# A change to a kernel

A Trainium2 kernel in raw Bass. Each change is traced through the code before it is run; then its result is given, and at the end why.

## The inputs

The reference program's inputs, by name, type and shape:

~~~text
x: float32 [8, 64, 64, 96]
L0_conv_in_proj_w: float32 [384, 96]
L0_conv_conv_w: float32 [192, 1, 3, 3]
L0_conv_conv_b: float32 [192]
L0_conv_x_proj_w: float32 [4, 38, 192]
L0_conv_dt_proj_w: float32 [4, 192, 6]
L0_conv_dt_proj_b: float32 [4, 192]
L0_conv_A_logs: float32 [768, 16]
L0_conv_Ds: float32 [768]
L0_conv_ln_g: float32 [192]
L0_conv_ln_b: float32 [192]
L0_conv_out_proj_w: float32 [96, 192]
L1_conv_W1: float32 [384, 96]
L1_conv_b1: float32 [384]
L1_conv_W2: float32 [96, 384]
L1_conv_b2: float32 [96]
L1_conv_coef: float32 [384, 3]
~~~

## The kernel

This version passes the check below. Parts that the changes do not touch are left out, as marked.

~~~python
from contextlib import ExitStack
import numpy as np
import concourse.bass as bass
from concourse import mybir
ALU = mybir.AluOpType
ACT = mybir.ActivationFunctionType
AX = mybir.AxisListType
F32 = mybir.dt.float32
F32R = mybir.dt.float32r
NB = 8
HW = 64
L = HW * HW
C = 96
# ... lines 14 to 18 left out
PADW = HW + 2
# ... lines 20 to 23 left out
HC2 = C // 2
def namer(nc, ctx, prefix):
    def sem(name):
        return ctx.enter_context(nc.semaphore(f"{prefix}_{name}"))
# ... lines 28 to 39 left out
def pre_phase(nc, ctx, T, S):
    sem = namer(nc, ctx, "pre")
# ... lines 42 to 47 left out
    xc = [T(f"xc{i}", [C, PADW, PADW]) for i in range(2)]
# ... lines 49 to 82 left out
    def gate_job(b, half, q, r):
        return NJOB * b + 8 + 6 * q + 2 + 2 * half + r
# ... lines 85 to 87 left out
    def sync(e):
        for t, n in ((win, "winT"), (cwr, "cwr"), (cb, "cb"), (cww, "cww"), (gmat, "gmat")):
            e.dma_start(t[:], S[n]).then_inc(weights_in, 16)
        def load(b):
            if b >= 2:
                e.wait_ge(split_made, b - 1)
            e.dma_start(xt[b % 2][:], S["xT"][b]).then_inc(x_in[b % 2], 16)
        def store(i, name, b, half, q):
            e.dma_start(S[name][b, half, :, q * 1024:(q + 1) * 1024], xs[:, i % NX, :]).then_inc(stored[i % NX], 16)
# ... lines 97 to 99 left out
        load(0)
        load(1)
        for b in range(NB):
            for q in range(4):
# ... lines 104 to 107 left out
                for half in range(2):
                    e.wait_ge(job_out, gate_job(b, half, q, 1) + 1)
                    store(gate_slot(b, half, q), "sz", b, half, q)
                if q == 1 and b + 2 < NB:
                    load(b + 2)
        store_wide(NB - 1, 3)
        for x in range(NX):
            e.wait_ge(stored[x], 16 * len(range(x, 16 * NB, NX)))
    def tensor(e):
# ... lines 117 to 119 left out
        def bank(job):
            if job >= NBANK:
                e.wait_ge(job_out, job - NBANK + 1)
            return ps[job % NBANK][0:C, :]
        def project(b, job, col, h0):
            o = bank(job)
            split_product(e, o, [w[:, col:col + C] for w in wins],
                          [x[:, h0 + 1:h0 + 9, 1:HW + 1] for x in xp[b % 2]]).then_inc(job_done)
        def conv(b, job, h0):
            o = bank(job)
            for t in range(9):
                i = split_product(e, o, [w[:, t, :] for w in wtap],
                                  [v[:, h0 + t // 3:h0 + t // 3 + 8, t % 3:t % 3 + HW] for v in xp[b % 2]], t == 0, t == 8)
# ... lines 133 to 136 left out
        for b in range(NB):
            e.wait_ge(split_made, b + 1)
            for r in range(8):
                project(b, NJOB * b + r, C, r * 8)
            for q in range(4):
                for r in range(2):
                    conv(b, conv_job(b, q, r), q * 16 + r * 8)
                for half in range(2):
                    for r in range(2):
                        project(b, gate_job(b, half, q, r), ND + half * C, q * 16 + r * 8)
                if q == 0 and b + 1 < NB:
                    group(b + 1)
    def vector(e):
        def stats(b):
# ... lines 151 to 158 left out
            e.scalar_tensor_tensor(mv[:, 1:2], mv[:, 0:1], mv[:, 0:1], mv[:, 1:2], ALU.mult, ALU.add).then_inc(stat_step)
# ... lines 160 to 165 left out
        def wide(b, q):
            i = wide_slot(b, q)
            acc = xs[:, i % NX, :].rearrange("p (h w) -> p h w", w=HW)
# ... lines 169 to 171 left out
            for t in range(9):
                v = xc[b % 2][:, q * 16 + t // 3:q * 16 + t // 3 + 16, t % 3:t % 3 + HW]
                if t == 0:
                    e.tensor_scalar(acc, v, cww[:, 0:1], None, ALU.mult).then_inc(tap_done)
                else:
                    e.wait_ge(tap_done, n + t)
                    e.scalar_tensor_tensor(acc, v, cww[:, t:t + 1], acc, ALU.mult, ALU.add).then_inc(tap_done)
# ... lines 179 to 191 left out
        for b in range(NB):
            for q in range(4):
                wide(b, q)
                if q == 0 and b + 1 < NB:
                    stats(b + 1)
    def scalar(e):
# ... lines 198 to 214 left out
        for b in range(NB):
            for r in range(8):
# ... lines 217 to 220 left out
                e.copy(xc[b % 2][:, r * 8 + 1:r * 8 + 9, 1:HW + 1],
                       ps[job % NBANK][0:C, :].rearrange("p (h w) -> p h w", w=HW)).then_inc(job_out)
            for q in range(4):
# ... lines 224 to 232 left out
                for half in range(2):
                    i = gate_slot(b, half, q)
                    slot_free(e, i)
                    for r in range(2):
                        job = gate_job(b, half, q, r)
                        e.wait_ge(job_done, job + 1)
                        e.activation(xs[:, i % NX, r * 512:(r + 1) * 512], ps[job % NBANK][0:C, :], ACT.Silu).then_inc(job_out)
                if q == 0 and b + 1 < NB:
                    rstd(b + 1)
                if q == 1 and b + 1 < NB:
                    normalise(b + 1)
        wide_silu(NB - 1, 3)
    def pool(e):
        for t in (xp[0][0], xp[0][1], xc[0], xp[1][0], xp[1][1], xc[1]):
            a = t[:].bitcast(F32) if t.dtype == F32R else t[:]
            for v in (a[:, 0, :], a[:, PADW - 1, :], a[:, 1:HW + 1, 0:1], a[:, 1:HW + 1, HW + 1:PADW]):
                e.memset(v, 0.0).then_inc(pads_set)
        e.wait_ge(pads_set, 24)
        for b in range(NB):
            v = xt[b % 2][:].rearrange("p (h w) -> p h w", w=HW)
            hi, lo = (t[:, 1:HW + 1, 1:HW + 1] for t in xp[b % 2])
# ... lines 254 to 256 left out
            e.tensor_copy(hi, v).then_inc(hi_made)
            e.wait_ge(hi_made, b + 1)
            e.tensor_tensor(lo, v, hi, ALU.subtract).then_inc(split_made)
    run_block(nc, sync, tensor, vector, scalar, pool)
def scan_phase(nc, ctx, T, S):
    sem = namer(nc, ctx, "scan")
# ... lines 263 to 286 left out
    psum = S["psumall"]
# ... lines 288 to 295 left out
    steps = [(b, k, ci, half) for b in range(NB) for k in range(NK) for ci in range(NCH) for half in range(2)]
# ... lines 297 to 301 left out
    ve_set = sem("ve_set")
# ... lines 303 to 328 left out
    def view(k, h, t0, n):
        if k % 2 == 0:
            return u[:, h, t0:t0 + n]
        return u[:, h, :].rearrange("p (h w) -> p w h", w=HW)[:, t0 // HW:(t0 + n) // HW, :]
    def shaped(ap, k):
        return ap if k % 2 == 0 else ap.rearrange("p (w h) -> p w h", h=HW)
# ... lines 335 to 349 left out
    def cell(un):
        b, k, ci, half, m, g, j = place(un)
        return (half * NJ + j) * NG + g
# ... lines 353 to 361 left out
    order = [("x", 0), ("dt", 0), ("dt", 1)] + [("rep", 0, i) for i in range(5)]
# ... lines 363 to 372 left out
    def sync(e):
        for t, n in consts:
            e.dma_start(t, S[n]).then_inc(consts_in, 16)
        def load_u(b):
# ... lines 377 to 379 left out
            for h in range(2):
                e.dma_start(u[:, h, :], S["xa"][b, h]).then_inc(u_in, 16)
        def spread_out(m):
# ... lines 383 to 387 left out
            e.dma_start(S["dl"][m % 2], dl).then_inc(dl_out, 16)
            e.wait_ge(dlu_made, m + 1)
            e.dma_start(S["dlu"][m % 2], dlu[:]).then_inc(dlu_out, 16)
        def spread_in(m):
            e.wait_ge(dlu_out, 16 * (m + 1))
            for j in range(NJ):
# ... lines 394 to 396 left out
                e.dma_start(dur[:, slot(m, j), :],
                            S["dlu"][m % 2, 32 * j:32 * j + 32, :].unsqueeze(1).to_broadcast([32, 4, TC])).then_inc(
                                dur_in[slot(m, j)], 16)
            e.wait_ge(dl_out, 16 * (m + 1))
            for j in range(NJ):
                if m >= 2:
                    e.wait_ge(exp_done, unit_of(m - 2, GB, j) + 1)
                e.dma_start(dlr[:, slot(m, j), :],
                            S["dl"][m % 2, 32 * j:32 * j + 32, :].unsqueeze(1).to_broadcast([32, 4, TC])).then_inc(
                                dlr_in[slot(m, j)], 16)
        def store_y(m):
            b, k, ci, half = steps[m]
            t0 = t_of(k, ci)
            e.wait_ge(y_copied, m + 1)
            e.dma_start(S["yk"][b, k, half, :, t0:t0 + TC], yt[:]).then_inc(y_stored, 16)
# ... lines 412 to 432 left out
    def tensor(e):
        def project(c, sub):
            b, k, ci, _ = steps[2 * c]
# ... lines 436 to 445 left out
        def delta(m):
            b, k, ci, half = steps[m]
            e.wait_ge(*held["dt", m])
            e.wait_ge(sx_copied, m // 2 + 1)
            for sub in range(2):
                r = e.matmul(stage[0:C, sub * 512:(sub + 1) * 512], dtw[C:C + NR, k * ND + half * C:k * ND + (half + 1) * C],
# ... lines 452 to 482 left out
        e.wait_ge(ve_set, 3)
        project(0, 0)
        project(0, 1)
# ... lines 486 to 490 left out
        for un in range(NUNIT + 12):
# ... lines 492 to 496 left out
            if n % 2 == 0:
                if x < 3 and n and n < NSTEP:
                    rep(c - 1, x + 2)
                if x in (4, 7) and c < NCHUNK:
                    project(c, x // 7)
# ... lines 502 to 508 left out
    def vector(e):
# ... lines 510 to 512 left out
        def delta(m):
            b, k, ci, half = steps[m]
            kk = k * 2 + half
# ... lines 516 to 519 left out
            e.scalar_tensor_tensor(dl, stage[0:C, :], dtb[:, kk:kk + 1], dlu[:], ALU.add, ALU.max).then_inc(dl_made)
# ... lines 521 to 525 left out
        def scan(un):
            b, k, ci, half, m, g, j = place(un)
# ... lines 528 to 543 left out
            e.tensor_tensor_scan(H[:, un % NH, ::step], decay[:, ::step], drive[:, ::step], init,
                                 ALU.mult, ALU.add).then_inc(scan_done)
        e.wait_ge(consts_in, NCONST)
        e.tensor_copy(selb[:], selbf).then_inc(ve_set)
        e.memset(c20[:], 20.0).then_inc(ve_set)
        e.tensor_scalar(ndtb[:], dtb[:], -1.0, 20.0, ALU.mult, ALU.add).then_inc(ve_set)
# ... lines 550 to 565 left out
    def scalar(e):
        def project(c):
# ... lines 568 to 570 left out
            e.copy(dts, stage[C:C + NR, :])
            e.copy(sx[:, c % 2, :], stage[0:C, :]).then_inc(sx_copied)
        def delta(m):
            b, k, ci, half = steps[m]
            kk = k * 2 + half
# ... lines 576 to 583 left out
        def rep(c, i):
            e.wait_ge(rep_done, rep_index(c, i) + 1)
            if i < NG:
                if c:
                    e.wait_ge(hc_done, unit_of(2 * c - 1, i, NJ - 1) + 1)
                else:
                    e.wait_ge(ve_set, 1)
                e.copy(crep[:, i, :], stage).then_inc(rep_out)
            else:
                if c:
                    e.wait_ge(pool_mul_done, 3 * 2 * c)
                e.copy(brep[:], stage).then_inc(rep_out)
        def exp(un):
            if un >= NUNIT:
                return
            b, k, ci, half, m, g, j = place(un)
            ae = ((k * 2 + half) * NJ + j) * NG + g
# ... lines 601 to 610 left out
        def carry(un):
# ... lines 612 to 614 left out
            e.copy(car[:, cc:cc + 1], H[:, un % NH, last:last + 1]).then_inc(carried)
        def copy_y(m):
# ... lines 617 to 619 left out
            e.copy(yt[:], yps[0:C, :]).then_inc(y_copied)
# ... lines 621 to 625 left out
        e.wait_ge(ve_set, 3)
        project(0)
# ... lines 628 to 633 left out
        for un in range(NUNIT + 12):
# ... lines 635 to 639 left out
            if n % 2 == 0:
                if 1 <= x <= 3 and n and n < NSTEP:
                    rep(c - 1, x + 1)
                if x == 8 and c < NCHUNK:
                    project(c)
# ... lines 645 to 653 left out
    def pool(e):
        def delta(m):
            b, k, ci, half = steps[m]
            e.wait_ge(dl_made, m + 1)
            e.wait_ge(u_in, 32 * (b + 1))
            e.tensor_tensor(shaped(dlu[:], k), shaped(dl, k), view(k, half, t_of(k, ci), TC), ALU.mult).then_inc(dlu_made)
# ... lines 660 to 665 left out
        def weigh(un):
            b, k, ci, half, m, g, j = place(un)
# ... lines 668 to 689 left out
def post_phase(nc, ctx, T, S):
    sem = namer(nc, ctx, "post")
    jm = T("jm", [C, C])
# ... lines 693 to 715 stand in the diff
    xu = [T(f"xu{i}", [128, 2, 512], F32R) for i in range(2)]
    hs = T("hs", [128, 2, 3, 512])
    s12 = T("s12", [128, 2, 128])
    cm = T("cm", [128, 8])
    w1s = [T(f"w1s{i}", [128, 2, HID], F32R) for i in range(2)]
    w1f = T("w1f", [128, HID])
# ... lines 722 to 745 stand in the diff
    pool_added = sem("pool_added")
    meaned = sem("meaned")
    squared = sem("squared")
# ... lines 749 to 752 left out
    gated = sem("gated")
    projected = sem("projected")
    x_squared = sem("x_squared")
    reduced = sem("reduced")
# ... lines 757 to 762 left out
    side_ve = sem("side_bank_read_ve")
    side_ac = sem("side_bank_read_ac")
    up_done = sem("up_done")
# ... lines 766 to 770 left out
    down_w_done = sem("down_w_done")
    down_h_done = sem("down_h_done")
    main_ve = sem("main_bank_read_ve")
    main_ac = sem("main_bank_read_ac")
    banks = {}
    def number(jobs, first, count, tally):
        held = []
        for key, reader in jobs:
            tally[reader] = tally.get(reader, 0) + 1
            n = len(held)
            held.append((reader, tally[reader]))
# ... lines 782 to 787 stand in the diff
                    yield ("var", b, t - 1), side_ac
                if t < 8:
                    yield ("mean", b, t), side_ve
            for n in range(16):
                yield ("project", b, n), side_ve
            for n in range(3):
                yield ("stat", b, n), side_ve
    def main_jobs():
        for b in range(NB):
            for n in range(12):
                yield ("up", b, n), main_ac if n % 2 else main_ve
            for q in range(32 + BACKLAG):
                if q < 32:
                    yield ("wide", b, q), main_ve
                if q >= BACKLAG:
                    yield ("back", b, q - BACKLAG), main_ve
# ... lines 804 to 814 stand in the diff
        return banks[key][0]
    def count(key):
        return banks[key][2]
    def take(e, key):
        o, held, _ = banks[key]
        if held:
            e.wait_ge(*held)
        return o
    terms = [(h, k, part) for k in (2, 0, 1, 3) for part in range(4) for h in range(2)]
    def adder(n):
        h, k, _ = terms[n]
        return pool_added if h and k else ve_added
    add_count = {}
    tally = {}
    for b in range(NB):
        for n in range(len(terms)):
# ... lines 831 to 846 stand in the diff
        lo, hi = half(b)
# ... lines 848 to 867 stand in the diff
        for t, n in consts:
            e.dma_start(t, S[n]).then_inc(consts_in, 16)
        def gather(b):
            nr = NRING if b == 0 else 2
            def load(n):
# ... lines 873 to 900 stand in the diff
                        e.wait_ge(gated, 8 * b + t - 1)
                    for h in range(2):
                        e.dma_start(sz[:, t % 2, h, :], S["sz"][b, h, :, t * 512:(t + 1) * 512]).then_inc(z_in[t % 2], 16)
                yield
# ... lines 905 to 914 stand in the diff
    def tensor(e):
# ... lines 916 to 926 stand in the diff
                    q = t - 1
                    o = take(e, ("var", b, q))
                    e.wait_ge(squared, 8 * b + q + 1)
# ... lines 930 to 932 left out
                if t < 8:
                    o = take(e, ("mean", b, t))
                    e.wait_ge(ve_added, add_count[b, 30])
                    e.wait_ge(pool_added, add_count[b, 31])
# ... lines 937 to 940 left out
            yv = y[0:C, :, :].rearrange("p a (h w) -> p a w h", w=HW)
            e.wait_ge(gated, 8 * (b + 1))
            for n in range(16):
# ... lines 944 to 950 stand in the diff
                yield
            o = take(e, ("stat", b, 0))
            e.wait_ge(reduced, 4 * (b + 1))
            e.wait_ge(ve_set, 2)
            for i in range(2):
                r = e.matmul(o[:, i:i + 1], s12[lo:hi, i, :], one[lo:hi, 0:1], start=True, stop=True)
            r.then_inc(stat1)
            o = take(e, ("stat", b, 1))
            e.wait_ge(side_ve, count(("stat", b, 0)))
# ... lines 960 to 963 left out
            o = take(e, ("stat", b, 2))
# ... lines 965 to 969 left out
        def resample(b):
            p = b % 2
            lo, hi = half(b)
            e.wait_ge(side_ve, count(("project", b, 15)))
            for n in range(12):
# ... lines 975 to 981 stand in the diff
                if t < 32:
                    o = take(e, ("wide", b, t))
                    if t == 0:
                        e.wait_ge(main_ve, count(("up", b, 10)))
                        e.wait_ge(main_ac, count(("up", b, 11)))
                        e.wait_ge(pool_set, 2)
                    for i in range(4):
                        for at in (0, 64):
                            r = e.matmul(o[at:at + 64, i * 128:(i + 1) * 128], t1v[at:at + 64, :, 4 * t + i], ut[at:at + 64, :],
                                         start=True, stop=True)
                    r.then_inc(wide_done)
                if t >= BACKLAG:
# ... lines 994 to 1003 stand in the diff
                    q = t - UPLAG
                    for i in range(3):
                        o = take(e, ("hidden", b, q, i))
                        e.wait_ge(main_ve, count(("wide", b, q)))
                        e.wait_ge(cm_step, 7 * b + 5)
# ... lines 1009 to 1029 stand in the diff
        e.memset(eps[:], 1e-5).then_inc(ve_set)
# ... lines 1031 to 1048 stand in the diff
                        w = w.rearrange("p (w h) -> p w h", h=HW)
                    else:
                        v = y[0:C, h, part * 1024:(part + 1) * 1024]
                    e.wait_ge(term_in[ring(b, n)], term_count(b, n))
                    if n >= 2:
                        e.wait_ge(adder(n - 2), add_count[b, n - 2])
                    if k:
                        e.tensor_tensor(v, v, w, ALU.add).then_inc(ve_added)
                    else:
                        e.scalar_tensor_tensor(v, w, dsum[:, h:h + 1], v, ALU.mult, ALU.add).then_inc(ve_added)
                yield
            for t in range(10):
# ... lines 1061 to 1067 left out
                if t < 8:
                    e.wait_ge(meaned, 8 * b + t + 1)
                    for h in range(2):
                        v = y[0:C, h, t * 512:(t + 1) * 512]
                        r = e.tensor_tensor(v, v, bank(("mean", b, t))[0:C, :], ALU.subtract)
                    r.then_inc(side_ve)
# ... lines 1074 to 1082 stand in the diff
                yield
            e.wait_ge(side_ve, count(("project", b, 15)))
            e.wait_ge(pool_set, 2)
# ... lines 1086 to 1097 stand in the diff
            if b:
                e.wait_ge(stat3, b)
            e.tensor_copy(cm[:, 0:2], bank(("stat", b, 0))[:, 0:2]).then_inc(side_ve)
            e.wait_ge(stat2, b + 1)
            e.tensor_copy(cm[:, 2:4], bank(("stat", b, 1))[:, 0:2]).then_inc(side_ve)
            e.wait_ge(side_ve, count(("stat", b, 1)))
# ... lines 1104 to 1118 left out
            if b >= 2:
                e.wait_ge(main_ve, count(("hidden", b - 2, 31, 2)))
            e.tensor_tensor(b1p[:, p, :], bank(("stat", b, 2))[:, 0:3], b1[:], ALU.add).then_inc(side_ve)
            e.wait_ge(side_ve, count(("stat", b, 2)))
            e.tensor_tensor(b1a[:, p, :], b1p[:, p, :], co[:, :, 2], ALU.mult).then_inc(cm_step)
            e.wait_ge(cm_step, 7 * b + 6)
            e.tensor_tensor(b1a[:, p, :], b1a[:, p, :], co[:, :, 1], ALU.add).then_inc(cm_step)
            yield
        def resample(b):
            p = b % 2
            lo, hi = half(b)
            for n in range(12):
                if n % 2 == 0:
                    e.wait_ge(up_done, 12 * b + n + 1)
                    if b:
                        e.wait_ge(down_h_done, 12 * b)
                    e.tensor_copy(t1[:, n * 512:(n + 1) * 512], bank(("up", b, n))[:]).then_inc(main_ve)
                yield
            for t in range(32 + BACKLAG):
                if t < 32:
                    e.wait_ge(hi_made, 32 * b + t + 1)
                    e.tensor_tensor(xu[1][:, t % 2, :], bank(("wide", b, t))[:], xu[0][:, t % 2, :], ALU.subtract).then_inc(main_ve)
                if t >= BACKLAG:
# ... lines 1142 to 1153 stand in the diff
                        v = hs[:, q % 2, i, :]
                        e.wait_ge(lin_made, 96 * b + 3 * q + i + 1)
# ... lines 1156 to 1166 stand in the diff
        interleave(gather, resample)
    def scalar(e):
# ... lines 1169 to 1175 stand in the diff
                    q = t - 2
                    e.wait_ge(scaled, 8 * b + q + 1)
                    for h in range(2):
                        v = y[0:C, h, q * 512:(q + 1) * 512]
                        r = e.activation(v, v, ACT.Identity, bias=lnb[:, h:h + 1], scale=lng[:, h:h + 1])
                    r.then_inc(affine_made)
                if 1 <= t < 9:
                    q = t - 1
                    v = rs[:, q % 2, :]
                    e.wait_ge(var_summed, 8 * b + q + 1)
                    if 8 * b + q >= 2:
                        e.wait_ge(scaled, 8 * b + q - 1)
                    e.activation(v, bank(("var", b, q))[0:C, :], ACT.Ln, bias=eps[0:C, :]).then_inc(side_ac)
                    e.wait_ge(side_ac, count(("var", b, q)))
                    e.activation(v, v, ACT.Exp, scale=-0.5).then_inc(rstd_made)
                if t < 8:
                    e.wait_ge(side_ve, count(("mean", b, t)))
                    if 8 * b + t:
                        e.wait_ge(var_summed, 8 * b + t)
                    e.activation(sq[:], y[0:C, :, t * 512:(t + 1) * 512], ACT.Square).then_inc(squared)
                yield
            for _ in range(16):
                yield
# ... lines 1199 to 1205 stand in the diff
            yield
            e.wait_ge(cm_step, 7 * b + 1)
            e.activation(cm[:, 5:6], cm[:, 4:5], ACT.Ln, bias=eps[:], scale=-1.0).then_inc(cm_ln)
            e.wait_ge(cm_ln, b + 1)
            e.activation(cm[:, 6:7], cm[:, 5:6], ACT.Exp, scale=-0.5).then_inc(cm_rstd)
            yield
            yield
            yield
        def resample(b):
            p = b % 2
            for n in range(12):
                if n % 2:
                    e.wait_ge(up_done, 12 * b + n + 1)
                    if b:
                        e.wait_ge(down_h_done, 12 * b)
                    e.copy(t1[:, n * 512:(n + 1) * 512], bank(("up", b, n))[:]).then_inc(main_ac)
                yield
            for t in range(32 + BACKLAG):
                if t < 32:
# ... lines 1225 to 1227 left out
                    e.copy(xu[0][:, t % 2, :], bank(("wide", b, t))[:]).then_inc(hi_made)
                if UPLAG <= t < 32 + UPLAG:
                    q = t - UPLAG
                    for i in range(3):
                        e.wait_ge(hidden_done, 96 * b + 3 * q + i + 1)
                        e.wait_ge(cm_step, 7 * (b + 1))
                        if 32 * b + q >= 2:
                            e.wait_ge(back_done, 32 * b + q - 1)
# ... lines 1236 to 1257 stand in the diff
                        w = w.rearrange("p (w h) -> p w h", h=HW)
                    else:
                        v = y[0:C, h, part * 1024:(part + 1) * 1024]
                    e.wait_ge(term_in[ring(b, n)], term_count(b, n))
                    if n >= 2:
                        e.wait_ge(adder(n - 2), add_count[b, n - 2])
                    e.tensor_tensor(v, v, w, ALU.add).then_inc(pool_added)
                yield
            for t in range(10):
                if t >= 2:
                    q = t - 2
                    e.wait_ge(affine_made, 8 * b + q + 1)
                    e.wait_ge(z_in[q % 2], 32 * (4 * b + q // 2 + 1))
                    for h in range(2):
                        v = y[0:C, h, q * 512:(q + 1) * 512]
                        r = e.tensor_tensor(v, v, sz[:, q % 2, h, :], ALU.mult)
                    r.then_inc(gated)
                yield
# ... lines 1276 to 1282 stand in the diff
def build_program(nc, S):
    with ExitStack() as top:
        psum = top.enter_context(nc.psum_tensor("psum", [128, 4096], F32))
        S["psumall"] = psum
        S["psum"] = [psum[:, i * 512:(i + 1) * 512] for i in range(8)]
        for name, shape in (("xa", [NB, 2, C, L]), ("sz", [NB, 2, C, L]), ("yk", [NB, NK, 2, C, L]),
                            ("dl", [2, C, TC]), ("dlu", [2, C, TC])):
            S[name] = nc.dram_tensor(f"scr_{name}", shape, F32, kind="Internal").ap()
        for phase in (pre_phase, scan_phase, post_phase):
            with ExitStack() as ctx:
                def T(n, shape, dt=F32):
                    return ctx.enter_context(nc.sbuf_tensor(n, shape, dt))
                phase(nc, ctx, T, S)
def halves(a):
    r = np.zeros((128,) + a.shape[1:], a.dtype)
    r[0:HC2], r[64:64 + HC2] = a[0:HC2], a[HC2:]
    return r
def constants():
    f = np.float32
    group = np.kron(np.eye(32), np.ones((3, 3)))
    ni, d = np.meshgrid(np.arange(4), np.arange(32), indexing="ij")
    p = (d * 4 + ni).ravel()
    selb = np.zeros((C, 8, 128), f)
# ... lines 1306 to 1310 left out
    sely = np.zeros((128, 32), f)
    sely[p, d.ravel()] = 1
    def mask(edge):
        r = np.ones(128)
# ... lines 1315 to 1317 left out
    def operator(edge):
        return np.real(np.fft.ifft(np.fft.fft(np.eye(128), axis=0) * mask(edge)[:, None], axis=0))
    up = 2 * operator(1.0)[:, ::2]
    dn = operator(0.5)[::2, :]
# ... lines 1322 to 1328 stand in the diff
    wi = k["L0_conv_in_proj_w"]
    xp = k["L0_conv_x_proj_w"]
    wx = np.zeros((NK, C + NR, ND), np.float32)
    wx[:, 0:32] = xp[:, 6:38]
    wx[:, C:] = xp[:, 0:6]
# ... lines 1334 to 1340 stand in the diff
        "cb": k["L0_conv_conv_b"].reshape(2, C).T,
        "wx": wx.reshape(NK, C + NR, 2, C).transpose(3, 0, 2, 1),
        "dtw": k["L0_conv_dt_proj_w"].transpose(2, 0, 1).reshape(NR, NK * ND),
        "dtb": k["L0_conv_dt_proj_b"].reshape(NK, 2, C).transpose(2, 0, 1).reshape(C, NK * 2),
        "ds": k["L0_conv_Ds"].reshape(NK, 2, C).transpose(2, 1, 0),
# ... lines 1346 to 1352 stand in the diff
        "coef": k["L1_conv_coef"].reshape(3, 128, 3).transpose(1, 0, 2),
        "b2": k["L1_conv_b2"].reshape(1, C),
    }
    return {n: np.ascontiguousarray(v) for n, v in a.items()}
def kernel(**inputs):
# ... lines 1358 to 1360 left out
    data.update(constants())
    nc = _bacc.Bacc("TRN2", target_bir_lowering=False, num_devices=1)
    arrays, S = {}, {}
# ... lines 1364 to 1370 stand in the diff
~~~

## The check

Each version is built for the chip and then run in the instruction-level simulator with its race detector on. The run must end, and the outputs must be finite and agree with the reference within bounds. A version can fail by a data race, a semaphore race, a deadlock, NaN or inf, wrong values, a read of memory that it has not written, or a refusal by the build. The simulator fills memory that was never written with NaN and refuses most reads of bytes that still belong to an earlier tile.

## Change 1, to the kernel above

~~~diff
--- before.py
+++ after.py
@@ -693,23 +693,25 @@
     lng = T("lng", [C, 2])
     lnb = T("lnb", [C, 2])
     eps = T("eps2", [128, 1])
-    wo = T("wo", [C, 2, 128])
+    wo = T("wo", [C, 2, C])
     w1t = T("w1t", [128, HID])
     b1 = T("b1", [128, 3])
-    w2s = T("w2s", [128, 3, 128])
+    w2s = T("w2s", [128, 3, C])
     co = T("co", [128, 3, 3])
     b2 = T("b2", [1, C])
+    crb = T("crb", [128, C])
     ut = T("ut", [128, 128])
-    dn = T("dn", [128, 128])
+    dn = T("dn", [128, 64])
     g2 = T("g2", [128, 128])
-    one = T("one", [128, 64])
+    one = T("one", [128, 128])
     ds = T("ds", [C, 2, NK])
     dsum = T("dsum", [C, 2])
     y = T("y", [128, 2, L])
-    x1 = T("x1", [128, HW, C])
+    x1 = T("x1", [128, C, HW])
     t1 = T("t1", [128, 64 * 128])
-    t2 = T("t2", [128, 128, C])
-    tmp = T("tmp", [C, 2, 1024])
+    t2 = T("t2", [128, C, 128])
+    NTERM = 4
+    tmp = T("tmp", [C, NTERM, 1024])
     sz = T("szt", [C, 2, 2, 512])
     sq = tmp[:, 0, :].rearrange("p (a l) -> p a l", a=2)
     rs = tmp[:, 1, :].rearrange("p (a l) -> p a l", a=2)
@@ -722,24 +724,26 @@
     b1p = T("b1p", [128, 2, 3])
     b1a = T("b1a", [128, 2, 3])
     cr = T("cr", [1, C])
-    w2t = t2[:, 0:3, :]
     t1v = t1[:, :].rearrange("p (c h) -> p c h", h=128)
     t3 = t1[:, 0:C * 64]
     ps = S["psum"]
     NRES = 6
     NRING = 12
     UPLAG, BACKLAG = 1, 3
+    IDLE = 4
     consts = ((jm[:], "jmat"), (lng[:], "lng"), (lnb[:], "lnb"), (wo[:], "woT"), (w1t[:], "w1T"), (b1[:], "b1"),
-              (w2t, "w2T"), (co[:], "coef"), (b2[:], "b2"), (ut[0:64, :], "upT"), (ut[64:128, :], "upT"),
+              (w2s[:], "w2T"), (co[:], "coef"), (b2[:], "b2"), (ut[0:64, :], "upT"), (ut[64:128, :], "upT"),
               (dn[:], "dnT"), (g2[:], "gmat2"), (ds[:], "ds"))
     NCONST = 16 * len(consts)
     consts_in = sem("consts_in")
     ve_set = sem("ve_set")
     pool_set = sem("pool_set")
     cr_sum = sem("cr_sum")
+    cr_spread = sem("cr_spread")
+    bias_added = sem("bias_added")
     x1_in = [sem(f"x1_in{i}") for i in range(2)]
     x1_out = [sem(f"x1_out{i}") for i in range(2)]
-    y_in = sem("y_in")
+    y_in = [sem(f"y_in{i}") for i in range(4)]
     term_in = [sem(f"term_in{i}") for i in range(NRING)]
     z_in = [sem(f"z_in{i}") for i in range(2)]
     ve_added = sem("ve_added")
@@ -782,6 +786,7 @@
             banks[key] = (ps[first + n % count], held[n - count] if n >= count else None, tally[reader])
     def side_jobs():
         yield ("cr",), side_ve
+        yield ("crb",), side_ve
         for b in range(NB):
             for t in range(9):
                 if t >= 1:
@@ -804,11 +809,11 @@
                 if UPLAG <= q < 32 + UPLAG:
                     for i in range(3):
                         yield ("hidden", b, q - UPLAG, i), main_ve
-            for n in range(25):
-                if n % 2 == 0 and n:
+            for n in range(13):
+                if n < 12:
+                    yield ("down_w", b, n), main_ac
+                if n:
                     yield ("down_h", b, n - 1), main_ve
-                if n < 24:
-                    yield ("down_w", b, n), main_ac
     number(side_jobs(), NRES, 8 - NRES, {})
     number(main_jobs(), 0, NRES, {})
     def bank(key):
@@ -831,16 +836,16 @@
             tally[adder(n)] = tally.get(adder(n), 0) + 1
             add_count[b, n] = tally[adder(n)]
     def ring(b, n):
-        return n % NRING if b == 0 else n % 2
+        return n % NRING if b == 0 else n % NTERM
     def term_tile(b, n):
         if b == 0:
-            r = t2[0:C, :, :].rearrange("p a c -> p (a c)").rearrange("p (n l) -> p n l", l=1024)
+            r = t2[0:C, :, :].rearrange("p c a -> p (c a)").rearrange("p (n l) -> p n l", l=1024)
             return r[:, n % NRING, :]
-        return tmp[:, n % 2, :]
+        return tmp[:, n % NTERM, :]
     def term_count(b, n):
         if b == 0:
             return 16 * (n // NRING + 1)
-        return 16 * (len(range(n % 2, 32, NRING)) + (b - 1) * 16 + n // 2 + 1)
+        return 16 * (len(range(n % NTERM, 32, NRING)) + (b - 1) * (32 // NTERM) + n // NTERM + 1)
     def half(b):
         return 64 * (b % 2), 64 * (b % 2) + 64
     def xb(b):
@@ -848,20 +853,31 @@
         return x1[lo:hi, :, :]
     def xsq(b):
         lo, hi = half(b)
-        return y[lo:hi, :, :].rearrange("p a l -> p (a l)")[:, 0:HW * C].rearrange("p (w c) -> p w c", c=C)
+        return y[lo:hi, :, :].rearrange("p a l -> p (a l)")[:, 0:HW * C].rearrange("p (c w) -> p c w", w=HW)
+    SLOTS = IDLE + 32 + 10 + 16 + 8 + 4
+    LEAD = IDLE + 16
+    def pace(n):
+        if n < 12:
+            return 0
+        if n < 20:
+            return 2
+        if n < 46:
+            return 1
+        return 2
     def interleave(gather, resample):
-        side = gather(0)
-        for _ in range(59):
+        side = (None for b in range(NB) for _ in gather(b))
+        for _ in range(SLOTS + LEAD):
             next(side)
+        done = SLOTS + LEAD
         for b in range(NB):
             for n, _ in enumerate(resample(b)):
-                if n == 11:
-                    for _ in side:
-                        pass
-                if n == 12:
-                    side = gather(b + 1) if b + 1 < NB else iter(())
-                for _ in range(1 + (n < 24)):
-                    next(side, None)
+                for _ in range(pace(n)):
+                    if done < min(SLOTS * (b + 2) + LEAD, SLOTS * NB):
+                        next(side)
+                        done += 1
+            while done < min(SLOTS * (b + 2) + LEAD, SLOTS * NB):
+                next(side)
+                done += 1
         for _ in side:
             pass
     def sync(e):
@@ -873,28 +889,32 @@
                 h, k, part = terms[n]
                 src = S["yk"][b, k, h] if k else S["xa"][b, h]
                 if b == 0 and n == 0:
-                    e.wait_ge(side_ve, count(("cr",)))
-                    e.wait_ge(ve_set, 5)
+                    e.wait_ge(side_ve, count(("crb",)))
                 if b and n == 0:
                     e.wait_ge(var_summed, 8 * b)
-                if b and n == 1:
                     e.wait_ge(scaled, 8 * b)
                 if n >= nr:
                     e.wait_ge(adder(n - nr), add_count[b, n - nr])
                 e.dma_start(term_tile(b, n), src[:, part * 1024:(part + 1) * 1024]).then_inc(term_in[ring(b, n)], 16)
-            if b >= 2:
-                e.wait_ge(x1_out[b % 2], 16 * (b // 2))
-            e.dma_start(xb(b).rearrange("p w c -> p (w c)"), S["xh"][b]).then_inc(x1_in[b % 2], 16)
             if b:
                 e.wait_ge(reduced, 4 * b)
-            for h in range(2):
-                e.dma_start(y[0:C, h, :], S["yk"][b, 0, h]).then_inc(y_in, 16)
-            for n in range(nr - 1):
+            for part in range(4):
+                cols = slice(part * 1024, (part + 1) * 1024)
+                e.dma_start(y[0:C, :, cols], S["yk"][b, 0, :, :, cols].rearrange("a p l -> p a l")).then_inc(y_in[part], 16)
+                if part == 0:
+                    load(0)
+                    load(1)
+            for n in range(2, nr - 1):
                 load(n)
+            for _ in range(IDLE):
+                yield
             for n in range(len(terms)):
                 if n + nr - 1 < len(terms):
                     load(n + nr - 1)
                 yield
+            if b >= 2:
+                e.wait_ge(x1_out[b % 2], 16 * (b // 2))
+            e.dma_start(xb(b).rearrange("p c w -> p (c w)"), S["xh"][b]).then_inc(x1_in[b % 2], 16)
             for t in range(10):
                 if t < 8:
                     if 8 * b + t >= 2:
@@ -905,10 +925,10 @@
             for _ in range(16 + 8 + 4):
                 yield
         def resample(b):
-            for _ in range(12 + 32 + BACKLAG + 25):
-                yield
-            e.wait_ge(main_ve, count(("down_h", b, 23)))
-            e.dma_start(S["out"][b], xb(b).rearrange("p w c -> p (w c)")).then_inc(x1_out[b % 2], 16)
+            for _ in range(12 + 32 + BACKLAG + 13):
+                yield
+            e.wait_ge(main_ve, count(("down_h", b, 11)))
+            e.dma_start(S["out"][b], xb(b).rearrange("p c w -> p (c w)")).then_inc(x1_out[b % 2], 16)
         interleave(gather, resample)
         for i in range(2):
             e.wait_ge(x1_out[i], 16 * (NB // 2))
@@ -916,11 +936,14 @@
         e.wait_ge(consts_in, NCONST)
         o = take(e, ("cr",))
         for i in range(3):
-            r = e.matmul(o[0:1, 0:C], co[:, i, 0:1], w2t[:, i, :], start=i == 0, stop=i == 2)
+            r = e.matmul(o[0:1, 0:C], co[:, i, 0:1], w2s[:, i, :], start=i == 0, stop=i == 2)
         r.then_inc(cr_sum)
+        o = take(e, ("crb",))
+        e.wait_ge(side_ve, count(("cr",)))
+        e.matmul(o[:, 0:C], one[0:1, :], cr[:], start=True, stop=True).then_inc(cr_spread)
         def gather(b):
             lo, hi = half(b)
-            for _ in range(32):
+            for _ in range(IDLE + 32):
                 yield
             for t in range(10):
                 if 1 <= t < 9:
@@ -944,7 +967,7 @@
                 o = take(e, ("project", b, n))
                 for w in range(4):
                     for h in range(2):
-                        r = e.matmul(o[lo:hi, w * 128:(w + 1) * 128], yv[:, h, 4 * n + w, :], wo[:, h, :], start=h == 0, stop=h == 1)
+                        r = e.matmul(o[lo:hi, w * C:(w + 1) * C], yv[:, h, 4 * n + w, :], wo[:, h, :], start=h == 0, stop=h == 1)
                 r.then_inc(projected)
                 yield
             for _ in range(8):
@@ -975,7 +998,7 @@
                 o = take(e, ("up", b, n))
                 for i in range(4):
                     for at, c in ((0, 0), (64, HC2)):
-                        r = e.matmul(o[at:at + 64, i * 128:(i + 1) * 128], xb(b)[:, :, 4 * n + i + c], ut[lo:hi, :], start=True, stop=True)
+                        r = e.matmul(o[at:at + 64, i * 128:(i + 1) * 128], xb(b)[:, 4 * n + i + c, :], ut[lo:hi, :], start=True, stop=True)
                 r.then_inc(up_done)
                 yield
             for t in range(32 + BACKLAG):
@@ -994,10 +1017,9 @@
                     q = t - BACKLAG
                     o = take(e, ("back", b, q))
                     e.wait_ge(main_ve, count(("hidden", b, q, 2)))
-                    e.wait_ge(ve_set, 5)
                     for i in range(4):
                         for j in range(3):
-                            r = e.matmul(o[:, i * 128:(i + 1) * 128], hs[:, q % 2, j, i * 128:(i + 1) * 128], w2s[:, j, :],
+                            r = e.matmul(o[:, i * C:(i + 1) * C], hs[:, q % 2, j, i * 128:(i + 1) * 128], w2s[:, j, :],
                                          start=j == 0, stop=j == 2)
                     r.then_inc(back_done)
                 if UPLAG <= t < 32 + UPLAG:
@@ -1009,21 +1031,17 @@
                         split_product(e, o[:], [w[:, p, i * 128:(i + 1) * 128] for w in w1s],
                                       [x[:, q % 2, :] for x in xu]).then_inc(hidden_done)
                 yield
-            for n in range(25):
-                if n % 2 == 0 and n:
-                    c0 = 4 * (n - 1) - 4
+            for n in range(13):
+                if n < 12:
+                    o = take(e, ("down_w", b, n))
+                    e.wait_ge(main_ve, count(("back", b, 31)))
+                    for i in range(8):
+                        r = e.matmul(o[:, i * 64:(i + 1) * 64], t2[:, 8 * n + i, :], dn[:], start=True, stop=True)
+                    r.then_inc(down_w_done)
+                if n:
                     o = take(e, ("down_h", b, n - 1))
                     e.wait_ge(main_ac, count(("down_w", b, n - 1)))
-                    e.wait_ge(side_ve, count(("cr",)))
-                    e.matmul(o[lo:hi, :], dn[:, 0:64], t3[:, c0 * 64:(c0 + 8) * 64], start=True, stop=False)
-                    e.matmul(o[lo:hi, :], one[0:1, :], cr[0:1, c0:c0 + 8].unsqueeze(2).to_broadcast([1, 8, 64]),
-                             start=False, stop=True).then_inc(down_h_done)
-                if n < 24:
-                    o = take(e, ("down_w", b, n))
-                    e.wait_ge(main_ve, count(("back", b, 31)))
-                    for i in range(4):
-                        r = e.matmul(o[:, i * 128:(i + 1) * 128], t2[:, :, 4 * n + i], dn[:], start=True, stop=True)
-                    r.then_inc(down_w_done)
+                    e.matmul(o[lo:hi, :], dn[:], t3[:, (n - 1) * 512:n * 512], start=True, stop=True).then_inc(down_h_done)
                 yield
         interleave(gather, resample)
     def vector(e):
@@ -1031,18 +1049,19 @@
         e.memset(one[:], 1.0).then_inc(ve_set)
         e.wait_ge(consts_in, NCONST)
         e.tensor_reduce(dsum[:], ds[:], AX.X, ALU.add).then_inc(ve_set)
-        e.memset(w2s[:], 0.0).then_inc(ve_set)
-        e.wait_ge(ve_set, 4)
-        e.tensor_copy(w2s[:, :, 0:C], w2t).then_inc(ve_set)
         e.wait_ge(cr_sum, 1)
         e.tensor_tensor(cr[:], bank(("cr",))[0:1, 0:C], b2[:], ALU.add).then_inc(side_ve)
+        e.wait_ge(cr_spread, 1)
+        e.tensor_copy(crb[:], bank(("crb",))[:, 0:C]).then_inc(side_ve)
         def gather(b):
             p = b % 2
             lo, hi = half(b)
-            e.wait_ge(y_in, 32 * (b + 1))
+            for _ in range(IDLE):
+                yield
             for n in range(32):
                 h, k, part = terms[n]
                 if adder(n) is ve_added:
+                    e.wait_ge(y_in[part], 16 * (b + 1))
                     w = term_tile(b, n)
                     if k % 2:
                         v = y[0:C, h, :].rearrange("p (h w) -> p w h", w=HW)[:, part * 16:part * 16 + 16, :]
@@ -1074,9 +1093,9 @@
                 yield
             e.wait_ge(x1_in[b % 2], 16 * (b // 2 + 1))
             for n in range(16):
-                v = xb(b)[:, 4 * n:4 * n + 4, :]
+                v = xb(b)[:, :, 4 * n:4 * n + 4]
                 e.wait_ge(projected, 16 * b + n + 1)
-                e.tensor_tensor(v, v, bank(("project", b, n))[lo:hi, :].rearrange("p (w c) -> p w c", c=128)[:, :, 0:C],
+                e.tensor_tensor(v, v, bank(("project", b, n))[lo:hi, 0:4 * C].rearrange("p (w c) -> p c w", c=C),
                                 ALU.add).then_inc(side_ve)
                 yield
             for _ in range(4):
@@ -1086,12 +1105,12 @@
             if b:
                 e.wait_ge(stat1, b)
             for c0, at in ((0, 0), (HC2, 64)):
-                e.tensor_reduce(s12[lo:hi, 0, at:at + HC2], xb(b).rearrange("p w c -> p c w")[:, c0:c0 + HC2, :], AX.X,
+                e.tensor_reduce(s12[lo:hi, 0, at:at + HC2], xb(b)[:, c0:c0 + HC2, :], AX.X,
                                 ALU.add).then_inc(reduced)
                 yield
             e.wait_ge(x_squared, 4 * (b + 1))
             for c0, at in ((0, 0), (HC2, 64)):
-                e.tensor_reduce(s12[lo:hi, 1, at:at + HC2], xsq(b).rearrange("p w c -> p c w")[:, c0:c0 + HC2, :], AX.X,
+                e.tensor_reduce(s12[lo:hi, 1, at:at + HC2], xsq(b)[:, c0:c0 + HC2, :], AX.X,
                                 ALU.add).then_inc(reduced)
                 yield
             e.wait_ge(stat1, b + 1)
@@ -1142,12 +1161,12 @@
                     q = t - BACKLAG
                     e.wait_ge(back_done, 32 * b + q + 1)
                     if b:
-                        e.wait_ge(down_w_done, 24 * b)
+                        e.wait_ge(down_w_done, 12 * b)
                     else:
                         e.wait_ge(ve_added, add_count[0, 30])
                         e.wait_ge(pool_added, add_count[0, 31])
-                    e.tensor_copy(t2[:, 4 * q:4 * q + 4, :],
-                                  bank(("back", b, q))[:].rearrange("p (h c) -> p h c", c=128)[:, :, 0:C]).then_inc(main_ve)
+                    e.tensor_copy(t2[:, :, 4 * q:4 * q + 4],
+                                  bank(("back", b, q))[:, 0:4 * C].rearrange("p (h c) -> p c h", c=C)).then_inc(main_ve)
                 if UPLAG <= t < 32 + UPLAG:
                     q = t - UPLAG
                     for i in range(3):
@@ -1156,11 +1175,11 @@
                         e.scalar_tensor_tensor(v, bank(("hidden", b, q, i))[:], b1p[:, p, i:i + 1], v, ALU.add,
                                                ALU.mult).then_inc(main_ve)
                 yield
-            for n in range(25):
-                if n % 2 == 0 and n:
-                    c0 = 4 * (n - 1) - 4
-                    xc = xb(b)[:, :, c0:c0 + 8].rearrange("p w c -> p c w")
-                    e.wait_ge(down_h_done, 12 * b + n // 2)
+            e.wait_ge(bias_added, 4 * (b + 1))
+            for n in range(13):
+                if n:
+                    xc = xb(b)[:, 8 * (n - 1):8 * n, :]
+                    e.wait_ge(down_h_done, 12 * b + n)
                     e.tensor_tensor(xc, xc, bank(("down_h", b, n - 1))[lo:hi, :].rearrange("p (c w) -> p c w", w=64),
                                     ALU.add).then_inc(main_ve)
                 yield
@@ -1169,7 +1188,7 @@
         e.wait_ge(consts_in, NCONST)
         e.wait_ge(ve_set, 1)
         def gather(b):
-            for _ in range(32):
+            for _ in range(IDLE + 32):
                 yield
             for t in range(10):
                 if t >= 2:
@@ -1199,7 +1218,7 @@
             e.wait_ge(side_ve, count(("project", b, 15)))
             e.wait_ge(projected, 16 * (b + 1))
             for i in range(4):
-                e.activation(xsq(b)[:, 16 * i:16 * i + 16, :], xb(b)[:, 16 * i:16 * i + 16, :], ACT.Square).then_inc(x_squared)
+                e.activation(xsq(b)[:, 24 * i:24 * i + 24, :], xb(b)[:, 24 * i:24 * i + 24, :], ACT.Square).then_inc(x_squared)
                 yield
             for _ in range(4):
                 yield
@@ -1236,22 +1255,23 @@
                         e.activation(hs[:, q % 2, i, :], bank(("hidden", b, q, i))[:], ACT.Identity, bias=b1a[:, p, i:i + 1],
                                      scale=co[:, i, 2:3]).then_inc(lin_made)
                 yield
-            for n in range(25):
-                if n < 24:
-                    e.wait_ge(down_w_done, 24 * b + n + 1)
+            for n in range(13):
+                if n < 12:
+                    e.wait_ge(down_w_done, 12 * b + n + 1)
                     e.wait_ge(wide_done, 32 * (b + 1))
-                    e.copy(t3[:, n * 256:(n + 1) * 256].rearrange("p (c w) -> p c w", w=64),
-                           bank(("down_w", b, n))[:].rearrange("p (c w) -> p c w", w=128)[:, :, 0:64]).then_inc(main_ac)
+                    e.copy(t3[:, n * 512:(n + 1) * 512], bank(("down_w", b, n))[:]).then_inc(main_ac)
                 yield
         interleave(gather, resample)
     def pool(e):
         e.memset(t1[:, HC2 * 128:], 0.0).then_inc(pool_set)
         e.memset(s12[:], 0.0).then_inc(pool_set)
         def gather(b):
-            e.wait_ge(y_in, 32 * (b + 1))
+            for _ in range(IDLE):
+                yield
             for n in range(32):
                 h, k, part = terms[n]
                 if adder(n) is pool_added:
+                    e.wait_ge(y_in[part], 16 * (b + 1))
                     w = term_tile(b, n)
                     if k % 2:
                         v = y[0:C, h, :].rearrange("p (h w) -> p w h", w=HW)[:, part * 16:part * 16 + 16, :]
@@ -1276,7 +1296,20 @@
             for _ in range(16 + 8 + 4):
                 yield
         def resample(b):
-            for _ in range(12 + 32 + BACKLAG + 25):
+            lo, hi = half(b)
+            for _ in range(12):
+                yield
+            if b == 0:
+                e.wait_ge(side_ve, count(("crb",)))
+            e.wait_ge(up_done, 12 * (b + 1))
+            e.wait_ge(reduced, 4 * (b + 1))
+            e.wait_ge(x_squared, 4 * (b + 1))
+            for i in range(4):
+                v = xb(b)[:, 24 * i:24 * i + 24, :]
+                e.tensor_tensor(v, v, crb[lo:hi, 24 * i:24 * i + 24].unsqueeze(2).to_broadcast([64, 24, HW]),
+                                ALU.add).then_inc(bias_added)
+                yield
+            for _ in range(32 + BACKLAG - 4 + 13):
                 yield
         interleave(gather, resample)
     run_block(nc, sync, tensor, vector, scalar, pool)
@@ -1322,7 +1355,7 @@
     return {"gmat": (group / 3).astype(f), "gmat2": halves(halves((group / (3 * L)).astype(f)).T),
             "jmat": np.full((C, C), 1 / ND, f), "selb": selb, "sely": sely,
             "upT": np.ascontiguousarray(up.T).astype(f),
-            "dnT": np.concatenate([dn.T, np.zeros((128, 64))], axis=1).astype(f)}
+            "dnT": np.ascontiguousarray(dn.T).astype(f)}
 def lay_out(i):
     k = {n: np.asarray(v) for n, v in i.items()}
     x = k["x"]
@@ -1334,7 +1367,7 @@
     wx[:, 64:96] = xp[:, 6:38]
     a = {
         "xT": x.reshape(NB, L, C).transpose(0, 2, 1),
-        "xh": x.reshape(NB, HW, HW * C),
+        "xh": x.transpose(0, 1, 3, 2).reshape(NB, HW, C * HW),
         "winT": wi.T,
         "cwr": np.broadcast_to(k["L0_conv_conv_w"].reshape(ND, 9)[0:C].T[None], (C, 9, C)),
         "cww": k["L0_conv_conv_w"].reshape(ND, 9)[C:],
@@ -1346,7 +1379,7 @@
         "alog": k["L0_conv_A_logs"].reshape(NK, 2, NJ, 32, NG, 4).transpose(3, 5, 0, 1, 2, 4).reshape(128, -1),
         "lng": k["L0_conv_ln_g"].reshape(2, C).T,
         "lnb": k["L0_conv_ln_b"].reshape(2, C).T,
-        "woT": np.pad(k["L0_conv_out_proj_w"].T.reshape(2, C, C).transpose(1, 0, 2), ((0, 0), (0, 0), (0, 32))),
+        "woT": k["L0_conv_out_proj_w"].T.reshape(2, C, C).transpose(1, 0, 2),
         "w1T": halves(k["L1_conv_W1"].T),
         "b1": k["L1_conv_b1"].reshape(3, 128).T,
         "w2T": k["L1_conv_W2"].T.reshape(3, 128, C).transpose(1, 0, 2),
@@ -1364,7 +1397,7 @@
     for name, a in data.items():
         arrays[f"in_{name}"] = a
         S[name] = nc.dram_tensor(f"in_{name}", a.shape, mybir.dt.from_np(a.dtype), kind="ExternalInput").ap()
-    S["out"] = nc.dram_tensor("out_0_dram", (NB, HW, HW * C), F32, kind="ExternalOutput").ap()
+    S["out"] = nc.dram_tensor("out_0_dram", (NB, HW, C * HW), F32, kind="ExternalOutput").ap()
     build_program(nc, S)
     r = _run(nc, [arrays], core_ids=[0])
-    return np.asarray(r.results[0]["out_0_dram"]).reshape(NB, HW, HW, C)
+    return np.asarray(r.results[0]["out_0_dram"]).reshape(NB, HW, C, HW).transpose(0, 1, 3, 2)
~~~

### Trace

1. The hunks, in diff order.
- Tiles: `wo`, `w2s`, `dn` shrink; `one` becomes [128,128]; `crb` is new; `x1` and `t2` go channel-major; `tmp` gets 4 slots.
- `w2t` goes, and `w2s` is now loaded directly. New `cr_spread`, `bias_added`, four `y_in`.
- Jobs: `("crb",)` on the side banks; 12 `down_w` and 12 `down_h` on the main banks.
- Ring and counts use `NTERM`; `interleave` uses `SLOTS`, `LEAD`, `pace`.
- sync: y arrives in four parts, and the x1 load moves after the terms.
- tensor: `crb` matmul, 96-wide project and back, 8-channel `down_w`.
- vector: w2s padding and `ve_set` 4 go; layouts change.
- scalar: squares by channels, `t3` copy of 512.
- pool: bias added in `resample`.
- Host: `dnT`, `xh`, `woT`, `out`.

2. Space in bytes per partition: t1 32768, t2 49152, y 32768, x1 24576, tmp 16384, sz 8192, xu 8192, hs 12288, s12 1024, w1s 6144, w1t and w1f 3072 (HID 384, from `reshape(3, 128)`), wo 768, w2s 1152, ut, g2 and one 1536, dn 256, four 384-byte tiles (jm, crb, cr, b2) 1536, and under 500 of small ones. That is about 200300. The Trainium skill's SBUF page gives about 208 KiB usable, 212992. It fits by some 12 KB.

3. Startup. Side jobs sit on banks 6 and 7: `cr` on 6, `crb` on 7, mean(0,0) on 6 held by `side_ve` 1, var(0,0) on 7 held by `side_ve` 2. Vector increments `side_ve` for cr, then crb, as tallied. The `crb` matmul reads `one` and `cr` after `side_ve` 1. Is the memset of `one` done by then? It precedes the cr add on vector, whose queue the Trainium skill (PSUM page) calls strict FIFO. The kernel uses the same form elsewhere: `e.copy(dts, ...)` carries no increment and only the next copy's `sx_copied` announces it.

4. Removing `e.wait_ge(ve_set, 4)` takes away one of vector's waits between writing `dsum` and using it as a pointer scalar. The skill's VectorE page warns that such a read can be stale without a semaphore. The new line `e.wait_ge(cr_spread, 1)` stands between: `cr_spread` follows tensor's wait on `side_ve` 1, raised by the cr add, which is behind the reduce. A full semaphore round trip therefore closes it, with other instructions between as well. `back` loses `ve_set` 5, but `w2s` is now a constant, and tensor waits `consts_in` first.

5. Slots per gather: sync 4+32+10+28 = 74; pool 4+32+10+28 = 74; scalar 4+32+10+16, then 4+4, then 4 = 74. Tensor and vector end in partly omitted lines, unchanged by the diff; their printed parts agree with 74. This matters because `next(side)` has no default now. Resample yields: sync 12+35+13 = 60, tensor, vector and scalar the same, pool 12+4+44 = 60.

6. Schedule: initially 94 slots, so gather(0) and 20 of gather(1). In resample(0), pace gives 16+26+28 = 70, then the while loop gives 4, reaching 168 = 148+20. Can sync block at gather(2)'s `x1_out` wait before issuing the store of batch 0? That wait is at slot 36 of gather(2), and only 20 are allowed before resample(0) ends, and the store is issued at that end. No cycle. For the last batches, min(..., 592) stops at eight gathers.

7. Is there a cycle through pool's new waits? At n=12 pool waits `up_done` 12(b+1), produced by tensor at n=0..11, when pace is 0. Vector and scalar drain those banks in the same slots. Vector waits `bias_added` at n=47, pool having issued it at n=12..15. Its increments lie in earlier slots, so progress continues.

8. `tmp` ring. For b>=1, term n is in slot n%4, and `term_count` is the b=0 count plus 8(b-1)+n//4+1. b=1, n=0: len(0,12,24)=3, plus 1, gives 64, the fourth increment of ring 0. b=2, n=31: ring 3 has 3+8+7+1 = 19, which is 304. Slots 0 and 1 alias `sq` and `rs`: load(0) now waits both `var_summed` 8b and `scaled` 8b before any reuse. Scalar writes `sq` only behind mean, which waits `ve_added` of term 30 and `pool_added` of term 31; these cover terms 28 and 29 by FIFO order. load(4) waits for adder(0).

9. `y` parts. DMAs wait `reduced` 4b, after the squares held in y are consumed. Terms n=0..7 are k=2, touching only columns of their part and waiting `y_in[part]`. The k=1 views touch all columns; vector (n=0,2,4,6) and pool (n=1,3,5,7) have by then each waited all four parts. Batch 1 waits 32 on each; batch 0's 16 was waited before. No read precedes its bytes.

10. Bias race on `x1`: pool writes xb(b) while others might read. Readers are the up matmuls (`up_done`), vector's reduces (`reduced`) and scalar's squares (`x_squared`), each waited to the full count. Vector's later adds wait `bias_added` 4(b+1), and the store waits the last `down_h`. Gather(b+1) works in the other partition half. `crb[lo:hi]` is written before `side_ve` of crb, which pool waits at b=0.

11. Shapes. Project writes 4*96 = 384 columns, and vector reads `0:4*C` as (w c). Back uses 384 likewise, and t2[:,c,4q+i] receives h=4q+i. down_w n=0 uses channels 0..7, n=11 uses 88..95, 8*64 = 512 columns, one bank. `t3` n=11 ends at 6144, its size. down_h gives [64,512] for channels 8(n-1)..8n. All orientations match `xh` and the final transpose. The cr bias was formerly accumulated in PSUM and is now added beforehand: the same sum.

12. `down_w` per batch is 12: vector waits `12 * b`, scalar 12b+n+1. `down_h_done` stays 12 per batch, and the up copies still wait 12b before overwriting t1, hence t3. `t3` writes wait `wide_done`. main_ac and main_ve tallies follow tensor's new job order. In slot n tensor issues down_w n, then down_h n-1 against scalar's copy from slot n-1, so no wait looks forward.

13. Pool's add has both SBUF inputs starting at the same partition, no PSUM operand, fp32; a stride-0 broadcast is an ordinary step. The five new semaphores are few against the 256 on the core, of which some are reserved.

14. Nothing was left open beyond the unseen yields. The riskiest new access is pool's in-place bias on `x1`, closed by `e.wait_ge(up_done, 12 * (b + 1))` with `reduced` and `x_squared`. The forecast is that the version passes.

Verdict before the run: it passes the check (chance of passing: 87 in 100).

### Result

The version failed with a data race.

~~~text
RaceCondition: Single-core race (core 0)
WRITE(tmp) without proper synchronization with prior op WRITE(tmp) that updates post_term_in1 to 64, but this WRITE only waited on post_term_in1 >= 48. Both are SDMA packets (numbered per (queue, engine) ring, over the whole run, in the order their producers registered them): prior is packets on HWDGE queue of SP (qSPDynamicHW) engines 0,1,2,3,4,5,6,7,8,9,10,11,12,13,14,15 (#2536 on engine 0); current is packets on HWDGE queue of SP (qSPDynamicHW) engines 0,1,2,3,4,5,6,7,8,9,10,11,12,13,14,15 (#2540 on engine 0): same ring (engine 0), but no packet from #2536 up to (not including) #2540 carrie [cut]
Prior Instruction I-93119 :  SP DMACopy out=[dt.float32@tmp_set+1024:[[4096, 96], [1, 1024]]] in=[dt.float32@scr_yk_set+5111808:[[4096, 96], [1, 1024]]] queue=qSPDynamicHW mode=Copy oob_is_err=True cce_op=AluOpType.bypass single_packet=False ant_dge_precooked=True  update:S[post_term_in1]+=16
Current Instruction I-93123 :  SP DMACopy out=[dt.float32@tmp_set+1024:[[4096, 96], [1, 1024]]] in=[dt.float32@scr_yk_set+5111808:[[4096, 96], [1, 1024]]] queue=qSPDynamicHW mode=Copy oob_is_err=True cce_op=AluOpType.bypass single_packet=False ant_dge_precooked=True  update:S[post_term_in1]+=16
~~~

## Trying a fix

Prior and current write both fill slot 1 (`tmp_set+1024`) from offset 5111808, which is 3145728 + 1572864 + 393216: b=1, k=2, h=1, part 0, term 1. The prior one raises `post_term_in1` to 64, and the current one is ordered only behind 48, the three loads of batch 0 on ring 1. The cut text is not needed. For b>=1 `nr` is still 2. The change's new `load(1)` beside y part 0 issues term 1; `range(2, nr - 1)` is empty; then `load(n + nr - 1)` at n=0 issues term 1 again. The three y DMAs between fit #2536 and #2540. A repair must issue each term once, at the depth that `ring` uses. `nr` equal to `NTERM` does both; dropping `load(1)` would leave a ring of four fed two deep.

~~~diff
--- before.py
+++ after.py
@@ -885,5 +885,5 @@
             e.dma_start(t, S[n]).then_inc(consts_in, 16)
         def gather(b):
-            nr = NRING if b == 0 else 2
+            nr = NRING if b == 0 else NTERM
             def load(n):
                 h, k, part = terms[n]
~~~

With `nr` at 4, terms 0 and 1 come first, `range(2, 3)` gives term 2, and slots 0 to 28 give terms 3 to 31, once each, matching `term_count`. Reuse in a batch waits `adder(n - 4)`; across batches `scaled` and `var_summed` follow terms 28 to 31. No space or slot total changes. The remaining risk is a later fault that this race hid, in the bias, the channel-major layout or left-out lines. Chance of passing: 88 in 100.

The patched version failed with a data race.

~~~text
RaceCondition: Serialization hazard (Pool instruction with Q7 core 0 reading SBUF partitions 64-79 then Pool instruction with Q7 core 4 reading SBUF partitions 64-79): the earlier instruction is Pool instruction #4208 and engine Pool is only synchronized with Pool instructions through #4207 when the current instruction issues; two Q7 cores both reading, or both writing, the same 16 SBUF partitions at the same time can corrupt data and hang the Pool engine (seen on trn2 hardware). Make the Pool engine wait for the earlier instruction's completion before it issues the current one.
Earlier instruction:
I-118213 :  PL TensorTensor wait:S[post_x_squared]>=8 out=[dt.float32@x1_set+393216:[[6144, 64], [1, 1536]]] in=[dt.float32@x1_set+393216:[[6144, 64], [1, 1536]], dt.float32@crb_set+6144:[[96, 64], [1, 24], [0, 64]]] op=AluOpType.add  update:S[post_bias_added]++1
Current instruction:
[cut]
~~~

### A second try, on top of the first

The first fault is gone; a fault that it hid now shows. Earlier is the bias add of batch 1, i=0: start partition 64, where core 0 reads 64-79. The current line is cut. By the code it is likely term 17 of gather(2): 20 slots of it precede resample(1), and `pace(12)` adds terms 16 and 17, of which 17 is Pool's. It starts at 0 on `C` partitions, so core 4 reads 64-79. The change set this off by putting the bias on `xb(b)` between such terms. Every odd batch with a later gather meets it, and terms between the four adds meet it the other way too. Pool has to wait at each switch. Issuing all four adds in one slot leaves one switch out, closed by `bias_added`; the switch in was covered, as "through #4207" shows.

~~~diff
--- before.py
+++ after.py
@@ -1309,6 +1309,7 @@
                 e.tensor_tensor(v, v, crb[lo:hi, 24 * i:24 * i + 24].unsqueeze(2).to_broadcast([64, 24, HW]),
                                 ALU.add).then_inc(bias_added)
-                yield
-            for _ in range(32 + BACKLAG - 4 + 13):
+            e.wait_ge(bias_added, 4 * (b + 1))
+            yield
+            for _ in range(32 + BACKLAG - 1 + 13):
                 yield
         interleave(gather, resample)
~~~

After the four adds, all on one core mapping, Pool waits for 4 * (b + 1) before any term or gate. The switch in stays behind `up_done`, whose bank waits follow vector's earlier terms. Yields stay 12 + 1 + 47 = 60. The wait counts only adds already issued, and the adds need nothing from later slots, so no deadlock arises. A further hidden fault in later batches or in the values remains the main risk. Chance of passing: 86 in 100.

The patched version passed the check.

The first run confirms the first cause: the double load is gone. The last shows that both edits together pass; the patched version was not run on a chip. The patch cures both faults. It gives up Pool's terms between the bias adds, and its wait adds order that even batches do not need. "as "through #4207" shows" is false: that count holds at the later instruction's issue. The switch in still has no direct wait. The first try's "at the depth that `ring` uses" is too strict: with `load(1)` dropped for b>=1 only and `nr` left at 2 there, each term is also issued once, and each reuse waits for `adder(n - 2)`, later than the ring of four needs.

## Why change 1 failed

The first rule is the message's, and the Trainium skill's DMA page agrees: a write after an earlier write is not ordered even within one ring, so something that shows the first complete, such as a wait on its completion semaphore, must stand between two DMA writes of the same bytes. Before the change `for n in range(nr - 1)` gave only `load(0)` with nr = 2, so the loop's `load(1)` was the first.

The second rule is that two Q7 cores must not read, or write, the same 16 partitions at once. Cores are counted from the start partition, as the message shows, and consecutive Pool instructions are no barrier between them, as the skill's GPSIMD page says. Before the change Pool's `resample` only yielded, so no start at 64 came between its terms.

A chip would likely be harmed (not run). The two writes carry equal bytes, but the extra 16 brings ring 1 to 80, which is `term_count(1, 5)`. Pool's add of term 5 can then pass before term 5 lands and read term 1.

The trace in hindsight. Step 8 is where it first went wrong. It computed `term_count` values but never the increments that should meet them, and the load calls in sync were never enumerated. It wrote "load(4) waits for adder(0)", assuming nr = 4; the printed line makes that wait `adder(2)`. Slot 1 receives nine increments per batch against the eight that `32 // NTERM` counts.

Step 13 compared the start partitions within one Pool add, not with those of the Pool instructions next to it. Step 10 asked only about bytes of `x1`, and this hazard needs no shared bytes. Listing Pool's order in resample(1) from n=12, with start partitions, would have shown 64, then 0, then 64 again. Step 14 is false where it calls this add closed: its three waits order other engines' reads of `x1`, and none holds back the Pool instruction that follows the add.

To carry over. When a prefetch prologue is rewritten or a ring grows, list every load call of one batch from prologue and steady loop with the actual depth variable, and match the increments per slot to the wait formula. When work is added to Pool, list the start partitions of its instructions in issue order, and where two of them, neighbours or further apart, differ in start partition and their partitions overlap, look for an order that makes the later one issue only after the earlier one has completed.
